# A change to a kernel

A Trainium2 kernel in raw Bass. Each change is traced through the code before it is run; then its result is given, and at the end why.

## The kernel

This version passes the check below. Parts that the changes do not touch are left out, as marked.

~~~python
import itertools
from contextlib import ExitStack
import concourse.bass as bass
import numpy as np
from concourse import mybir
F32 = mybir.dt.float32
F32R = mybir.dt.float32r
I32 = mybir.dt.int32
U32 = mybir.dt.uint32
ALU = mybir.AluOpType
ACT = mybir.ActivationFunctionType
AXIS = mybir.AxisListType
P = 128
B = 512
E = 128
T = 26
V = 12500
NF = T + 1
NUM_DENSE, PAD_DENSE = 13, 16
TILE = 128
TILES = B // TILE
HALF = 64
HALVES = B // HALF
QUAD = 32
GROUP = P // QUAD
BOTTOM = [(1, 4), (4, 2), (2, 1)]
N_BOTTOM = sum(mt for _, mt in BOTTOM)
BIAS_COLS = [sum(mt for _, mt in BOTTOM[:n]) for n in range(len(BOTTOM))]
GATHERS = T // 2
BANK_GATHERS = [4, 4, 4, 1]
BANKS = len(BANK_GATHERS)
BANK_AT = [sum(BANK_GATHERS[:j]) for j in range(BANKS)]
BANK_FEATURE = [NF - 2 * sum(BANK_GATHERS[:j + 1]) for j in range(BANKS)]
TWICE = 5
TWICE_AT = NF - TWICE
KT = 3
SLOTS = KT * GROUP
LATE = GROUP - 1
QUAD_ORDER = [LATE, 0, 1, 2]
TOP = [(KT, 1024), (8, 1024), (8, 512), (4, 256)]
WIDE = 512
GROUPS = [(0, 0), (0, 1), (1, 0), (1, 1), (2, 0), (3, 0)]
SPLIT_GROUPS = 5
GROUP_TILES = [TOP[layer][0] for layer, _ in GROUPS[:SPLIT_GROUPS]]
GROUP_AT = [sum(GROUP_TILES[:g]) for g in range(SPLIT_GROUPS)]
SPLIT = sum(GROUP_TILES)
TOP_BIAS = 1536
CHUNK = 8
CHUNKS = HALF // (GROUP * CHUNK)
PLAIN = 2 * KT
PIECES = SPLIT + 2
STAGES = 4
ROW_RING = 14
def piece_of(g, k):
    p = GROUP_AT[g] + k
    return p if p < PLAIN else p + 2
def products(kt):
    out = []
    for first in range(0, kt, 4):
        ks = range(first, min(first + 4, kt))
        for k in ks:
            out += [(k, "hi", "hi"), (k, "hi", "lo")]
        out += [(k, "lo", "hi") for k in ks]
    return out
def order():
    work = []
    def bottom(*groups):
        work.extend(("bottom", i) for i in groups)
    def bank(k, j):
        if k < HALVES:
            work.append(("bank", k * BANKS + j))
    def first(k):
        if k < HALVES:
            work.append(("first", k))
    def piece(*pieces):
        work.extend(("piece", p) for p in pieces)
    def chunk(k, c):
        if k < HALVES:
            work.append(("chunk", k * CHUNKS + c))
    def place(k):
        if k < HALVES:
            work.append(("place", k))
    def plain(b):
        work.extend(("plain", b, g) for g in range(2))
    bottom(0, 1, 2)
    piece(0)
    bottom(3)
    piece(1, 2)
    bottom(4)
    bank(0, 0)
    piece(3, 4)
    bottom(5)
    piece(5, 6, 7)
    bottom(6)
    bank(0, 1)
    work.append(("halve",))
    first(0)
    first(1)
    bank(0, 2)
    bank(0, 3)
    plain(0)
    piece(8, 9)
    chunk(0, 0)
    chunk(0, 1)
    place(0)
    plain(1)
    piece(10)
    bank(1, 0)
    plain(2)
    piece(11, 12)
    plain(3)
    piece(13, 14)
    bank(1, 1)
    piece(15, 16, 17)
    bank(1, 2)
    bank(1, 3)
    chunk(1, 0)
    chunk(1, 1)
    place(1)
    piece(18, 19)
    bank(2, 0)
    for b in range(TILES):
        def mm(g, start=0, end=None):
            n = len(products(TOP[GROUPS[g][0]][0]))
            end = n if end is None else end
            work.append(("mm", b, g, start, end))
            if end == n:
                work.append(("take", b, g))
        def turn(g):
            work.append(("turn", b, g))
        def low(g):
            work.append(("low", b, g))
        early = b == 0
        k0, k1 = 2 * b + 2, 2 * b + 3
        mm(0)
        if early:
            piece(20, 21)
        mm(1, 0, 4)
        turn(0)
        mm(1, 4)
        low(0)
        bank(k0, 1)
        if early:
            piece(22, 23)
        mm(2, 0, 4)
        turn(1)
        mm(2, 4, 12)
        low(1)
        mm(2, 12)
        first(k0)
        bank(k0, 2)
        bank(k0, 3)
        if early:
            piece(24, 25)
        mm(3, 0, 4)
        turn(2)
        mm(3, 4, 12)
        low(2)
        if early:
            piece(26, 27)
        chunk(k0, 0)
        chunk(k0, 1)
        place(k0)
        mm(3, 12)
        bank(k1, 0)
        if early:
            piece(28, 29, 30, 31)
        mm(4, 0, 4)
        turn(3)
        mm(4, 4, 12)
        low(3)
        bank(k1, 1)
        first(k1)
        mm(4, 12)
        bank(k1, 2)
        bank(k1, 3)
        chunk(k1, 0)
        turn(4)
        chunk(k1, 1)
        place(k1)
        bank(k1 + 1, 0)
        mm(5)
    return work
def dlrm(nc, cat, dense, emb, bottom_w, top_w, top_w3, biases, bias0, bias12, bias3, last_w, last_bias, identity, s_mask, out):
    work = order()
    turns = [x for x in work if x[0] in ("bank", "turn")]
    turn_at = {x: n for n, x in enumerate(turns)}
    accs = [("bottom", i) for i in range(N_BOTTOM)] + [x for x in work if x[0] == "plain"] + [x for x in work if x[0] == "take"]
    acc_at = {x: n for n, x in enumerate(accs)}
    N_PLAIN = 2 * TILES
    def dve_takes(n):
        return sum(x[0] == "plain" or x[0] == "take" and x[2] < 5 for x in accs[:n])
    def turned_tops(b, g):
        return b * 5 + g + 1
    def split_tops(b, g):
        return b * 4 + g + 1
    ctx = ExitStack()
    with ctx:
        def sb(name, shape, dt=F32):
            return ctx.enter_context(nc.sbuf_tensor(name, shape, dt))
        def sem(name):
            return ctx.enter_context(nc.semaphore(name))
# ... lines 203 to 208 left out
        bias = sb("bias", [P, N_BOTTOM])
        bias_top = sb("bias_top", [P, TOP_BIAS])
        last_bias_all = sb("last_bias_all", [P, 1])
        score = sb("score", [P, 1])
        logits = sb("logits", [P, TILES])
        w_hi = sb("w_hi", [P, SPLIT, WIDE], F32R)
        w_lo = sb("w_lo", [P, SPLIT, WIDE], F32R)
# ... lines 216 to 220 left out
        pairs = sb("pairs", [P, KT, HALF])
# ... lines 222 to 225 left out
        bias3_all = staged[:, 2, 0:256]
        last_all = staged[:, 2, 256:512]
        with nc.sbuf_tensor("w_bottom", [P, 14 * P], F32) as w_bottom, nc.sbuf_tensor("plain", [P, 2, B], F32) as plain, \
                nc.sbuf_tensor("bottom_hi", [P, B], F32R) as bottom_hi, nc.sbuf_tensor("bottom_lo", [P, B], F32R) as bottom_lo, \
                nc.sbuf_tensor("bias0_all", [P, 1024], F32) as bias0_all, \
                nc.sbuf_tensor("wrap", [P, HALVES * GATHERS], F32) as wrap, \
                nc.sbuf_tensor("row_f", [P, HALVES * GATHERS], F32) as row_f:
            with nc.sbuf_tensor("hidden", [P, 4, B], F32) as hidden:
                pass
            with nc.sbuf_tensor("wb_hi", [P, 2, WIDE], F32R) as wb_hi, nc.sbuf_tensor("wb_lo", [P, 2, WIDE], F32R) as wb_lo:
                pass
        drained = sb("drained", [P, 2, WIDE])
        xt2 = sb("xt2", [P, 4, TILE])
        xt_hi, xt_lo = [], []
        for n in range(2):
            xt_hi.append(sb(f"xt{n}_hi", [P, 8, TILE], F32R))
            xt_lo.append(sb(f"xt{n}_lo", [P, 8, TILE], F32R))
        product = drained[:, 0, 0:256]
        turned = ctx.enter_context(nc.psum_tensor("turned", [P, 2, 4, P], F32))
        dots_ps = ctx.enter_context(nc.psum_tensor("dots_ps", [P, 2, CHUNK, P], F32))
        acc = ctx.enter_context(nc.psum_tensor("acc", [P, 2, B], F32))
# ... lines 247 to 259 left out
        group_done = sem("group_done")
        act_taken, dve_taken = sem("act_taken"), sem("dve_taken")
        turned_done = sem("turned_done")
        act_moved, dve_moved = sem("act_moved"), sem("dve_moved")
# ... lines 264 to 266 left out
        a_placed, b_placed = sem("a_placed"), sem("b_placed")
        pairs_hi_ready, pairs_lo_ready = sem("pairs_hi_ready"), sem("pairs_lo_ready")
        x_hi_ready, x_lo_ready = sem("x_hi_ready"), sem("x_lo_ready")
        last_step = sem("last_step")
        bottom_at = [sum(kt * mt * P for kt, mt in BOTTOM[:n]) for n in range(len(BOTTOM) + 1)]
        bottom_groups = [(layer, m) for layer, (_, mt) in enumerate(BOTTOM) for m in range(mt)]
        def moves(u):
            k, j = divmod(u, BANKS)
            return k * (BANKS // 2) + j // 2 + 1
# ... lines 276 to 279 left out
        def half_samples(k):
            return slice(k % 2 * HALF, k % 2 * HALF + HALF)
        block = ctx.enter_context(nc.Block())
        @block.sync
        def _(sp):
# ... lines 285 to 294 left out
            for p in range(PIECES):
# ... lines 296 to 299 left out
                if p == 5:
                    sp.dma_start(bias0_all[:, :], bias0.partition_broadcast(P)).then_inc(bias0_loaded, 16)
                    sp.dma_start(mask[:, :], s_mask).then_inc(mask_loaded, 16)
                if p == 16:
                    sp.dma_start(bias_top[:, :], bias12.partition_broadcast(P)).then_inc(bias_top_loaded, 16)
            sp.wait_ge(w_lo_ready, PIECES - 2)
            sp.dma_start(w3, top_w3).then_inc(w3_loaded, 16)
            sp.wait_ge(w_lo_ready, PIECES - 1)
            sp.dma_start(bias3_all, bias3.partition_broadcast(P)).then_inc(last_loaded, 16)
# ... lines 309 to 315 left out
        def _(pool):
# ... lines 317 to 320 left out
            for k in range(HALVES):
                for j in range(BANKS):
                    for n in range(BANK_GATHERS[j]):
                        c = k * GATHERS + BANK_AT[j] + n
                        if c >= ROW_RING:
                            h, g = divmod(c - ROW_RING, GATHERS)
                            held = max(i for i in range(BANKS) if BANK_AT[i] <= g)
                            pool.wait_ge(turned_done, turn_at["bank", h * BANKS + held] + 1)
                        pool.indirect_dma_start(
                            rows[:, c % ROW_RING, :], None, emb,
                            bass.IndirectOffsetOnAxis(ap=row_index[:, c:c + 1], axis=0),
                        ).then_inc(gathered[k * BANKS + j], 16)
        @block.tensor
        def _(pe):
            def acc_free(n):
                if n < 2:
                    return
                held = accs[n - 2]
                if held[0] == "bottom":
                    pe.wait_ge(act_taken, n - 1)
                elif held[0] == "take" and held[2] == 5:
                    pe.wait_ge(last_step, 4 * held[1] + 1)
                else:
                    pe.wait_ge(dve_taken, dve_takes(n - 1))
            def turned_wait(n):
                if n < 2:
                    return
                what, *held = turns[n - 2]
                if what == "bank":
                    pe.wait_ge(dve_moved if held[0] % 2 else act_moved, moves(*held))
                elif held[1] < 4:
                    pe.wait_ge(x_lo_ready, split_tops(*held))
                else:
                    pe.wait_ge(x_hi_ready, turned_tops(*held))
            def bottom(i):
                layer, m = bottom_groups[i]
                kt = BOTTOM[layer][0]
                parts = PAD_DENSE if layer == 0 else P
                pe.wait_ge(bottom_loaded[layer], 16)
                if layer == 0:
                    pe.wait_ge(dense_loaded, 16)
                acc_free(i)
                for k in range(kt):
                    if m == 0 and layer > 0:
                        pe.wait_ge(act_taken, bottom_groups.index((layer - 1, k)) + 1)
                    at = bottom_at[layer] + (m * kt + k) * P
                    x = x_dense if layer == 0 else hidden[:, k, :] if layer == 1 else plain[:, k, :]
                    mm = pe.matmul(acc[:, i % 2, :], w_bottom[0:parts, at:at + P], x, start=k == 0, stop=k == kt - 1)
                mm.then_inc(group_done, 1)
            def plain_part(b, g):
                n = acc_at["plain", b, g]
                acc_free(n)
                pe.wait_ge(bottom_hi_ready, 1)
                pe.wait_ge(bottom_lo_ready, 1)
                pe.wait_ge(w_lo_ready, PLAIN + g + 1)
                x = slice(b * TILE, (b + 1) * TILE)
                pe.matmul(acc[:, n % 2, :], bottom_hi[:, x], wb_hi[:, g, :], start=True, stop=False)
                pe.matmul(acc[:, n % 2, :], bottom_hi[:, x], wb_lo[:, g, :], start=False, stop=False)
                pe.matmul(acc[:, n % 2, :], bottom_lo[:, x], wb_hi[:, g, :], start=False, stop=True).then_inc(group_done, 1)
            def bank(u):
                k, j = divmod(u, BANKS)
                n = turn_at["bank", u]
                pe.wait_ge(gathered[u], 16 * BANK_GATHERS[j])
                if u == 0:
                    pe.wait_ge(ident_loaded, 16)
                turned_wait(n)
                for g in range(BANK_GATHERS[j]):
                    c = k * GATHERS + BANK_AT[j] + g
                    tr = pe.transpose(turned[:, n % 2, g, :], rows[:, c % ROW_RING, :], ident[:, :])
                tr.then_inc(turned_done, 1)
            def chunk(n):
                k, c = divmod(n, CHUNKS)
                if c == 0:
                    pe.wait_ge(act_moved, moves(k * BANKS + 2))
                    pe.wait_ge(dve_moved, moves(k * BANKS + 3))
                    pe.wait_ge(first_moved, k + 1)
                if n >= 2:
                    pe.wait_ge(act_dot, n - 1)
                    pe.wait_ge(dve_dot, n - 1)
                for x in range(CHUNK):
                    i = c * CHUNK + x
                    mm = pe.matmul(dots_ps[:, n % 2, x, 0:GROUP * NF],
                                   feats[:, k % 2, i, :, :].rearrange("p s f -> p (s f)"), feats[:, k % 2, i, :, 0:NF],
                                   start=True, stop=True)
                mm.then_inc(chunk_done, 1)
            def mm(b, g, start, end):
                layer, part = GROUPS[g]
                n = acc_at["take", b, g]
                steps = products(TOP[layer][0])
                if start == 0:
                    acc_free(n)
# ... lines 412 to 438 left out
                if end == len(steps):
                    op.then_inc(group_done, 1)
            def turn(b, g):
                n = turn_at["turn", b, g]
                pe.wait_ge(dve_taken, dve_takes(acc_at["take", b, g] + 1))
                turned_wait(n)
                for m in range(4):
                    tr = pe.transpose(turned[:, n % 2, m, :], drained[:, (b * 5 + g) % 2, m * P:(m + 1) * P], ident[:, :])
                tr.then_inc(turned_done, 1)
            for what, *n in work:
                if what == "bottom":
                    bottom(*n)
                elif what == "plain":
                    plain_part(*n)
                elif what == "bank":
                    bank(*n)
                elif what == "chunk":
                    chunk(*n)
                elif what == "mm":
                    mm(*n)
                elif what == "turn":
                    turn(*n)
        @block.scalar
        def _(act):
            def bottom(i):
                layer, m = bottom_groups[i]
                act.wait_ge(group_done, i + 1)
                if i == 0:
                    act.wait_ge(bias_loaded, 16)
                to = hidden[:, m, :] if layer == 0 else plain[:, m, :] if layer == 1 else bottom_full[:, :]
                nc.scalar.activation(to, acc[:, i % 2, :], ACT.Relu, bias=bias[:, i:i + 1]).then_inc(act_taken, 1)
            def halve():
                act.wait_ge(act_taken, N_BOTTOM)
                nc.scalar.copy(bottom_hi[:, :], bottom_full[:, :]).then_inc(bottom_hi_ready, 1)
            def piece(p):
                act.wait_ge(staged_loaded[p % STAGES], 16 * (p // STAGES + 1))
                if p == PLAIN:
                    act.wait_ge(group_done, BIAS_COLS[2])
                nc.scalar.copy(split_into(w_hi, wb_hi, p), staged[:, p % STAGES, :]).then_inc(w_hi_ready, 1)
            def bank(u):
                k, j = divmod(u, BANKS)
                if j % 2:
                    return
                n = turn_at["bank", u]
                if k >= 2:
                    act.wait_ge(chunk_done, (k - 1) * CHUNKS)
                act.wait_ge(turned_done, n + 1)
                w = BANK_GATHERS[j]
                f = BANK_FEATURE[j]
                source = turned[:, n % 2, 0:w, :].rearrange("d n (u s i) -> d (n u) s i", u=2, s=GROUP)
                to = feats[:, k % 2, :, :, :].rearrange("d i s n -> d n s i")
                op = nc.scalar.copy(to[:, f:f + 2 * w, :, :], source)
                if j == 0:
                    op = nc.scalar.copy(to[:, NF:QUAD, :, :], source[:, TWICE_AT - f:TWICE_AT - f + TWICE, :, :])
                op.then_inc(act_moved, 1)
            def chunk(n):
                k, c = divmod(n, CHUNKS)
                if c == 0 and k > 0:
                    act.wait_ge(b_placed, 6 * k)
                act.wait_ge(chunk_done, n + 1)
                for s in range(2):
                    op = nc.scalar.copy(dot[0:QUAD, :, s, c * CHUNK:(c + 1) * CHUNK],
                                        dots_ps[QUAD * s:QUAD * s + QUAD, n % 2, :, s * NF:(s + 1) * NF].rearrange("p i c -> p c i"))
                op.then_inc(act_dot, 1)
            def place(k):
                b = k // 2
                last = (k + 1) * CHUNKS
                act.wait_ge(act_dot, last)
                act.wait_ge(dve_dot, last)
                if k > 0:
                    act.wait_ge(pairs_hi_ready, k)
                    act.wait_ge(pairs_lo_ready, k)
                for q in QUAD_ORDER:
                    nc.scalar.copy(pairs[QUAD * q:QUAD * q + QUAD, :, :],
                                   dot[0:QUAD, q * KT:(q + 1) * KT, :, :].rearrange("p t s i -> p t (s i)")).then_inc(a_placed, 1)
                act.wait_ge(b_placed, 6 * (k + 1))
                if b > 0:
                    act.wait_ge(group_done, acc_at["take", b - 1, 1] + 1)
                nc.scalar.copy(pairs_hi[:, :, half_samples(k)], pairs[:, :, :]).then_inc(pairs_hi_ready, 1)
            def turn(b, g):
                n = turn_at["turn", b, g]
                act.wait_ge(turned_done, n + 1)
                source = turned[:, n % 2, :, :].rearrange("p m i -> p (m i)")
                if g == 4:
                    op = nc.scalar.activation(xt2[:, :, :].rearrange("p m i -> p (m i)"), source, ACT.Relu)
                else:
                    layer, part = GROUPS[g]
                    op = nc.scalar.activation(xt_hi[layer][:, part * 4:part * 4 + 4, :].rearrange("p m i -> p (m i)"), source,
                                              ACT.Relu)
                op.then_inc(x_hi_ready, 1)
            for what, *n in work:
                if what == "bottom":
                    bottom(*n)
                elif what == "halve":
                    halve()
                elif what == "piece":
                    piece(*n)
                elif what == "bank":
                    bank(*n)
                elif what == "chunk":
                    chunk(*n)
                elif what == "place":
                    place(*n)
                elif what == "turn":
                    turn(*n)
        @block.vector
        def _(dve):
            def indices():
                dve.wait_ge(cat_loaded, 16)
                nc.vector.tensor_scalar(wrap[:, :], cat_i[:, :], 0.0, float(V), ALU.is_lt, ALU.mult).then_inc(index_step, 1)
                dve.wait_ge(index_step, 1)
                nc.vector.scalar_tensor_tensor(out=row_f[:, :], in0=cat_i[:, :], scalar=float(V - 1), in1=wrap[:, :],
                                               op0=ALU.min, op1=ALU.add).then_inc(index_step, 1)
                dve.wait_ge(base_ready, 2)
                dve.wait_ge(index_step, 2)
                nc.vector.scalar_tensor_tensor(out=row_index[:, :], in0=row_f[:, :], scalar=0.0, in1=table_base[:, :],
                                               op0=ALU.max, op1=ALU.add).then_inc(index_step, 1)
            def halve():
                dve.wait_ge(bottom_hi_ready, 1)
                nc.vector.tensor_tensor(bottom_lo[:, :], bottom_full[:, :], bottom_hi[:, :].bitcast(F32), ALU.subtract)\
                  .then_inc(bottom_lo_ready, 1)
            def plain_part(b, g):
                n = acc_at["plain", b, g]
                if b == 0 and g == 0:
                    dve.wait_ge(bias0_loaded, 16)
                dve.wait_ge(group_done, n + 1)
                nc.vector.tensor_tensor(partial[:, b, g, :], acc[:, n % 2, :], bias0_all[:, g * WIDE:(g + 1) * WIDE], ALU.add)\
                  .then_inc(dve_taken, 1)
            def piece(p):
                dve.wait_ge(w_hi_ready, p + 1)
                nc.vector.tensor_tensor(split_into(w_lo, wb_lo, p), staged[:, p % STAGES, :],
                                        split_into(w_hi, wb_hi, p).bitcast(F32), ALU.subtract).then_inc(w_lo_ready, 1)
            def first(k):
                if k >= 2:
                    dve.wait_ge(chunk_done, (k - 1) * CHUNKS)
                dve.wait_ge(act_taken, N_BOTTOM)
                nc.vector.tensor_copy(feats[:, k % 2, :, :, 0].rearrange("d i s -> d s i"),
                                      bottom_full[:, k * HALF:(k + 1) * HALF].rearrange("d (s i) -> d s i", s=GROUP))\
                  .then_inc(first_moved, 1)
            def bank(u):
                k, j = divmod(u, BANKS)
                if j % 2 == 0:
                    return
                n = turn_at["bank", u]
                if k >= 2:
                    dve.wait_ge(chunk_done, (k - 1) * CHUNKS)
                dve.wait_ge(turned_done, n + 1)
                w = BANK_GATHERS[j]
                f = BANK_FEATURE[j]
                nc.vector.tensor_copy(feats[:, k % 2, :, :, f:f + 2 * w].rearrange("d i s n -> d n s i"),
                                      turned[:, n % 2, 0:w, :].rearrange("d n (u s i) -> d (n u) s i", u=2, s=GROUP))\
                  .then_inc(dve_moved, 1)
            def chunk(n):
                k, c = divmod(n, CHUNKS)
                if c == 0 and k > 0:
                    dve.wait_ge(b_placed, 6 * k)
                dve.wait_ge(chunk_done, n + 1)
                for s in range(2, GROUP):
                    op = nc.vector.tensor_copy(
                        dot[0:QUAD, :, s, c * CHUNK:(c + 1) * CHUNK],
                        dots_ps[QUAD * s:QUAD * s + QUAD, n % 2, :, s * NF:(s + 1) * NF].rearrange("p i c -> p c i"))
                op.then_inc(dve_dot, 1)
            def place(k):
# ... lines 602 to 608 left out
                for n, q in enumerate(QUAD_ORDER):
                    dve.wait_ge(a_placed, GROUP * k + n + 1)
                    take_where(q, q * KT, SLOTS + q * KT).then_inc(b_placed, 1)
                    if q == LATE:
                        dve.wait_ge(b_placed, 6 * k + 1)
                        take_where(q, SLOTS, 2 * SLOTS).then_inc(b_placed, 1)
                dve.wait_ge(b_placed, 6 * k + 5)
                nc.vector.memset(pairs[0:1, 0, :], 0.0).then_inc(b_placed, 1)
                dve.wait_ge(pairs_hi_ready, k + 1)
                nc.vector.tensor_tensor(pairs_lo[:, :, half_samples(k)], pairs[:, :, :],
                                        pairs_hi[:, :, half_samples(k)].bitcast(F32), ALU.subtract).then_inc(pairs_lo_ready, 1)
            def take(b, g):
                n = acc_at["take", b, g]
                dve.wait_ge(group_done, n + 1)
                if g < 5:
                    m = b * 5 + g
                    if m >= 2:
                        v, e = divmod(m - 2, 5)
                        dve.wait_ge(turned_done, turn_at["turn", v, e] + 1)
                    if m == 0:
                        dve.wait_ge(dve_taken, N_PLAIN)
                    if m == 2:
                        dve.wait_ge(bias_top_loaded, 16)
                    if g == 0 and b > 0:
                        dve.wait_ge(last_step, 4 * b)
                    add = partial[:, b, g, :] if g < 2 else bias_top[:, (g - 2) * WIDE:(g - 1) * WIDE]
                    nc.vector.tensor_tensor(drained[:, m % 2, :], acc[:, n % 2, :], add, ALU.add).then_inc(dve_taken, 1)
                    return
                if b == 0:
                    dve.wait_ge(last_loaded, 48)
                dve.wait_ge(turned_done, turn_at["turn", b, 4] + 1)
                nc.vector.tensor_tensor(product, acc[:, n % 2, 0:256], bias3_all, ALU.add).then_inc(last_step, 1)
                dve.wait_ge(last_step, 4 * b + 1)
                nc.vector.scalar_tensor_tensor(out=product, in0=product, scalar=0.0, in1=last_all, op0=ALU.max, op1=ALU.mult)\
                  .then_inc(last_step, 1)
                dve.wait_ge(last_step, 4 * b + 2)
                nc.vector.tensor_reduce(score[:, :], product, AXIS.X, ALU.add).then_inc(last_step, 1)
                dve.wait_ge(last_step, 4 * b + 3)
                nc.vector.tensor_tensor(logits[:, b:b + 1], score[:, :], last_bias_all[:, :], ALU.add).then_inc(last_step, 1)
            def low(b, g):
                layer, part = GROUPS[g]
                n = turn_at["turn", b, g]
                dve.wait_ge(x_hi_ready, turned_tops(b, g))
                m = slice(part * 4, part * 4 + 4)
                nc.vector.scalar_tensor_tensor(out=xt_lo[layer][:, m, :].rearrange("p m i -> p (m i)"),
                                               in0=turned[:, n % 2, :, :].rearrange("p m i -> p (m i)"), scalar=0.0,
                                               in1=xt_hi[layer][:, m, :].rearrange("p m i -> p (m i)").bitcast(F32),
                                               op0=ALU.max, op1=ALU.subtract).then_inc(x_lo_ready, 1)
            nc.vector.memset(x_dense, 0.0).then_inc(zeroed, 1)
            indices()
            for what, *n in work:
                if what == "halve":
                    halve()
                elif what == "plain":
                    plain_part(*n)
                elif what == "piece":
                    piece(*n)
                elif what == "first":
                    first(*n)
                elif what == "bank":
                    bank(*n)
                elif what == "chunk":
                    chunk(*n)
                elif what == "place":
                    place(*n)
                elif what == "take":
                    take(*n)
                elif what == "low":
                    low(*n)
def table_of(feature):
    j = max(range(BANKS), key=lambda i: BANK_FEATURE[i] <= feature)
    return 2 * BANK_AT[j] + feature - BANK_FEATURE[j]
# ... lines 681 to 722 left out
def by_input_tile(w):
    return w.reshape(-1, P, w.shape[1]).transpose(1, 0, 2).reshape(P, -1)
def kernel(**inputs):
# ... lines 726 to 730 left out
    def dram(name, x):
        arrays[name] = np.ascontiguousarray(x)
        return nc.dram_tensor(name, x.shape, mybir.dt.from_np(x.dtype), kind="ExternalInput").ap()
# ... lines 734 to 737 left out
    pieces = []
    for layer, part in GROUPS[:SPLIT_GROUPS]:
# ... lines 740 to 742 left out
    top_w = np.concatenate(pieces, axis=1)
    bw0 = np.zeros((P, BOTTOM[0][1] * P), np.float32)
    bw0[0:PAD_DENSE] = a["bw0"]
    bottom_w = np.concatenate([bw0, by_output_tile(a["bw1"], 4), by_output_tile(a["bw2"], 2)], axis=1)
    biases = [a["bb0"], a["bb1"], a["bb2"]]
    cat = a["r_cat_features"].reshape(HALVES, HALF, GATHERS, 2).transpose(3, 1, 0, 2).reshape(P, HALVES * GATHERS)
# ... lines 749 to 754 left out
        dram("top_w3", by_input_tile(a["tw3"])),
# ... lines 756 to 764 left out
    out = nc.dram_tensor("out", (B, 1), F32, kind="ExternalOutput").ap()
# ... lines 766 to 769 left out
~~~

## The check

Each version is built for the chip and then run in the instruction-level simulator with its race detector on. The run must end, and the outputs must be finite and agree with the reference within bounds. A version can fail by a data race, a semaphore race, a deadlock, NaN or inf, wrong values, a read of memory that it has not written, or a refusal by the build. The simulator fills memory that was never written with NaN and refuses most reads of bytes that still belong to an earlier tile.

## Change 1, to the kernel above

~~~diff
--- before.py
+++ after.py
@@ -62,134 +62,21 @@
             out += [(k, "hi", "hi"), (k, "hi", "lo")]
         out += [(k, "lo", "hi") for k in ks]
     return out
-def order():
-    work = []
-    def bottom(*groups):
-        work.extend(("bottom", i) for i in groups)
-    def bank(k, j):
-        if k < HALVES:
-            work.append(("bank", k * BANKS + j))
-    def first(k):
-        if k < HALVES:
-            work.append(("first", k))
-    def piece(*pieces):
-        work.extend(("piece", p) for p in pieces)
-    def chunk(k, c):
-        if k < HALVES:
-            work.append(("chunk", k * CHUNKS + c))
-    def place(k):
-        if k < HALVES:
-            work.append(("place", k))
-    def plain(b):
-        work.extend(("plain", b, g) for g in range(2))
-    bottom(0, 1, 2)
-    piece(0)
-    bottom(3)
-    piece(1, 2)
-    bottom(4)
-    bank(0, 0)
-    piece(3, 4)
-    bottom(5)
-    piece(5, 6, 7)
-    bottom(6)
-    bank(0, 1)
-    work.append(("halve",))
-    first(0)
-    first(1)
-    bank(0, 2)
-    bank(0, 3)
-    plain(0)
-    piece(8, 9)
-    chunk(0, 0)
-    chunk(0, 1)
-    place(0)
-    plain(1)
-    piece(10)
-    bank(1, 0)
-    plain(2)
-    piece(11, 12)
-    plain(3)
-    piece(13, 14)
-    bank(1, 1)
-    piece(15, 16, 17)
-    bank(1, 2)
-    bank(1, 3)
-    chunk(1, 0)
-    chunk(1, 1)
-    place(1)
-    piece(18, 19)
-    bank(2, 0)
+TURNS = (
+    "bank0 bank1 bank2 bank3 bank4 bank5 bank6 bank7 bank8 bank9 turn0.0 bank10 bank11 turn0.1 bank12 bank13 "
+    "turn0.2 bank14 bank15 turn0.3 bank16 bank17 turn0.4 bank18 bank19 turn1.0 bank20 turn1.1 bank21 bank22 bank23 "
+    "turn1.2 bank24 turn1.3 bank25 bank26 bank27 turn1.4 turn2.0 bank28 bank29 turn2.1 bank30 bank31 turn2.2 "
+    "turn2.3 turn2.4 turn3.0 turn3.1 turn3.2 turn3.3 turn3.4 "
+).split()
+def dlrm(nc, cat, dense, emb, bottom_w, top_w, top_w3, biases, bias0, bias12, bias3, last_w, last_bias, identity, s_mask, out):
+    turn_at = {x: n for n, x in enumerate(TURNS)}
+    accs = [("bottom", i) for i in range(N_BOTTOM)] + [("part", b, g) for b in range(TILES) for g in range(2)] + [("top", 0, 0)]
     for b in range(TILES):
-        def mm(g, start=0, end=None):
-            n = len(products(TOP[GROUPS[g][0]][0]))
-            end = n if end is None else end
-            work.append(("mm", b, g, start, end))
-            if end == n:
-                work.append(("take", b, g))
-        def turn(g):
-            work.append(("turn", b, g))
-        def low(g):
-            work.append(("low", b, g))
-        early = b == 0
-        k0, k1 = 2 * b + 2, 2 * b + 3
-        mm(0)
-        if early:
-            piece(20, 21)
-        mm(1, 0, 4)
-        turn(0)
-        mm(1, 4)
-        low(0)
-        bank(k0, 1)
-        if early:
-            piece(22, 23)
-        mm(2, 0, 4)
-        turn(1)
-        mm(2, 4, 12)
-        low(1)
-        mm(2, 12)
-        first(k0)
-        bank(k0, 2)
-        bank(k0, 3)
-        if early:
-            piece(24, 25)
-        mm(3, 0, 4)
-        turn(2)
-        mm(3, 4, 12)
-        low(2)
-        if early:
-            piece(26, 27)
-        chunk(k0, 0)
-        chunk(k0, 1)
-        place(k0)
-        mm(3, 12)
-        bank(k1, 0)
-        if early:
-            piece(28, 29, 30, 31)
-        mm(4, 0, 4)
-        turn(3)
-        mm(4, 4, 12)
-        low(3)
-        bank(k1, 1)
-        first(k1)
-        mm(4, 12)
-        bank(k1, 2)
-        bank(k1, 3)
-        chunk(k1, 0)
-        turn(4)
-        chunk(k1, 1)
-        place(k1)
-        bank(k1 + 1, 0)
-        mm(5)
-    return work
-def dlrm(nc, cat, dense, emb, bottom_w, top_w, top_w3, biases, bias0, bias12, bias3, last_w, last_bias, identity, s_mask, out):
-    work = order()
-    turns = [x for x in work if x[0] in ("bank", "turn")]
-    turn_at = {x: n for n, x in enumerate(turns)}
-    accs = [("bottom", i) for i in range(N_BOTTOM)] + [x for x in work if x[0] == "plain"] + [x for x in work if x[0] == "take"]
+        accs += [("top", b, g) for g in range(1, 5)] + [("top", b + 1, 0)] * (b + 1 < TILES) + [("top", b, 5)]
     acc_at = {x: n for n, x in enumerate(accs)}
     N_PLAIN = 2 * TILES
     def dve_takes(n):
-        return sum(x[0] == "plain" or x[0] == "take" and x[2] < 5 for x in accs[:n])
+        return sum(x[0] == "part" or x[0] == "top" and x[2] < 5 for x in accs[:n])
     def turned_tops(b, g):
         return b * 5 + g + 1
     def split_tops(b, g):
@@ -209,6 +96,7 @@
         bias = sb("bias", [P, N_BOTTOM])
         bias_top = sb("bias_top", [P, TOP_BIAS])
         last_bias_all = sb("last_bias_all", [P, 1])
+        product = sb("product", [P, 256])
         score = sb("score", [P, 1])
         logits = sb("logits", [P, TILES])
         w_hi = sb("w_hi", [P, SPLIT, WIDE], F32R)
@@ -240,7 +128,6 @@
         for n in range(2):
             xt_hi.append(sb(f"xt{n}_hi", [P, 8, TILE], F32R))
             xt_lo.append(sb(f"xt{n}_lo", [P, 8, TILE], F32R))
-        product = drained[:, 0, 0:256]
         turned = ctx.enter_context(nc.psum_tensor("turned", [P, 2, 4, P], F32))
         dots_ps = ctx.enter_context(nc.psum_tensor("dots_ps", [P, 2, CHUNK, P], F32))
         acc = ctx.enter_context(nc.psum_tensor("acc", [P, 2, B], F32))
@@ -300,7 +187,7 @@
                 if p == 5:
                     sp.dma_start(bias0_all[:, :], bias0.partition_broadcast(P)).then_inc(bias0_loaded, 16)
                     sp.dma_start(mask[:, :], s_mask).then_inc(mask_loaded, 16)
-                if p == 16:
+                if p == 22:
                     sp.dma_start(bias_top[:, :], bias12.partition_broadcast(P)).then_inc(bias_top_loaded, 16)
             sp.wait_ge(w_lo_ready, PIECES - 2)
             sp.dma_start(w3, top_w3).then_inc(w3_loaded, 16)
@@ -325,7 +212,7 @@
                         if c >= ROW_RING:
                             h, g = divmod(c - ROW_RING, GATHERS)
                             held = max(i for i in range(BANKS) if BANK_AT[i] <= g)
-                            pool.wait_ge(turned_done, turn_at["bank", h * BANKS + held] + 1)
+                            pool.wait_ge(turned_done, turn_at[f"bank{h * BANKS + held}"] + 1)
                         pool.indirect_dma_start(
                             rows[:, c % ROW_RING, :], None, emb,
                             bass.IndirectOffsetOnAxis(ap=row_index[:, c:c + 1], axis=0),
@@ -338,20 +225,23 @@
                 held = accs[n - 2]
                 if held[0] == "bottom":
                     pe.wait_ge(act_taken, n - 1)
-                elif held[0] == "take" and held[2] == 5:
+                elif held[0] == "top" and held[2] == 5:
                     pe.wait_ge(last_step, 4 * held[1] + 1)
                 else:
                     pe.wait_ge(dve_taken, dve_takes(n - 1))
             def turned_wait(n):
                 if n < 2:
                     return
-                what, *held = turns[n - 2]
-                if what == "bank":
-                    pe.wait_ge(dve_moved if held[0] % 2 else act_moved, moves(*held))
-                elif held[1] < 4:
-                    pe.wait_ge(x_lo_ready, split_tops(*held))
+                held = TURNS[n - 2]
+                if held.startswith("bank"):
+                    u = int(held[4:])
+                    pe.wait_ge(dve_moved if u % 2 else act_moved, moves(u))
+                    return
+                b, g = map(int, held[4:].split("."))
+                if g < 4:
+                    pe.wait_ge(x_lo_ready, split_tops(b, g))
                 else:
-                    pe.wait_ge(x_hi_ready, turned_tops(*held))
+                    pe.wait_ge(x_hi_ready, turned_tops(b, g))
             def bottom(i):
                 layer, m = bottom_groups[i]
                 kt = BOTTOM[layer][0]
@@ -367,8 +257,8 @@
                     x = x_dense if layer == 0 else hidden[:, k, :] if layer == 1 else plain[:, k, :]
                     mm = pe.matmul(acc[:, i % 2, :], w_bottom[0:parts, at:at + P], x, start=k == 0, stop=k == kt - 1)
                 mm.then_inc(group_done, 1)
-            def plain_part(b, g):
-                n = acc_at["plain", b, g]
+            def bottom_part(b, g):
+                n = acc_at["part", b, g]
                 acc_free(n)
                 pe.wait_ge(bottom_hi_ready, 1)
                 pe.wait_ge(bottom_lo_ready, 1)
@@ -379,7 +269,7 @@
                 pe.matmul(acc[:, n % 2, :], bottom_lo[:, x], wb_hi[:, g, :], start=False, stop=True).then_inc(group_done, 1)
             def bank(u):
                 k, j = divmod(u, BANKS)
-                n = turn_at["bank", u]
+                n = turn_at[f"bank{u}"]
                 pe.wait_ge(gathered[u], 16 * BANK_GATHERS[j])
                 if u == 0:
                     pe.wait_ge(ident_loaded, 16)
@@ -403,9 +293,9 @@
                                    feats[:, k % 2, i, :, :].rearrange("p s f -> p (s f)"), feats[:, k % 2, i, :, 0:NF],
                                    start=True, stop=True)
                 mm.then_inc(chunk_done, 1)
-            def mm(b, g, start, end):
+            def top(b, g, start, end):
                 layer, part = GROUPS[g]
-                n = acc_at["take", b, g]
+                n = acc_at["top", b, g]
                 steps = products(TOP[layer][0])
                 if start == 0:
                     acc_free(n)
@@ -439,25 +329,35 @@
                 if end == len(steps):
                     op.then_inc(group_done, 1)
             def turn(b, g):
-                n = turn_at["turn", b, g]
-                pe.wait_ge(dve_taken, dve_takes(acc_at["take", b, g] + 1))
+                n = turn_at[f"turn{b}.{g}"]
+                pe.wait_ge(dve_taken, dve_takes(acc_at["top", b, g] + 1))
                 turned_wait(n)
                 for m in range(4):
                     tr = pe.transpose(turned[:, n % 2, m, :], drained[:, (b * 5 + g) % 2, m * P:(m + 1) * P], ident[:, :])
                 tr.then_inc(turned_done, 1)
-            for what, *n in work:
-                if what == "bottom":
-                    bottom(*n)
-                elif what == "plain":
-                    plain_part(*n)
-                elif what == "bank":
-                    bank(*n)
-                elif what == "chunk":
-                    chunk(*n)
-                elif what == "mm":
-                    mm(*n)
-                elif what == "turn":
-                    turn(*n)
+            bottom(0); bottom(1); bottom(2); bottom(3); bank(0); bottom(4)
+            bank(1); bottom(5); bank(2); bottom(6); bank(3); chunk(0)
+            chunk(1); bank(4); bottom_part(0, 0); bottom_part(0, 1); bottom_part(1, 0); bank(5)
+            bottom_part(1, 1); bottom_part(2, 0); bank(6); bottom_part(2, 1); bottom_part(3, 0); bank(7)
+            bottom_part(3, 1); chunk(2); chunk(3); bank(8); bank(9); top(0, 0, 0, 9)
+            top(0, 1, 0, 4); top(0, 1, 4, 9); turn(0, 0); bank(10); top(0, 2, 0, 4); top(0, 2, 4, 12)
+            bank(11); turn(0, 1); chunk(4); bank(12); chunk(5); top(0, 2, 12, 24)
+            bank(13); top(0, 3, 0, 4); top(0, 3, 4, 12); turn(0, 2); top(0, 3, 12, 24); bank(14)
+            bank(15); top(0, 4, 0, 4); top(0, 4, 4, 12); turn(0, 3); chunk(6); bank(16)
+            chunk(7); top(0, 4, 12, 24); bank(17); top(1, 0, 0, 9); turn(0, 4); bank(18)
+            top(0, 5, 0, 4); bank(19); turn(1, 0); top(1, 1, 0, 4); top(1, 1, 4, 9); top(1, 2, 0, 4)
+            chunk(8); bank(20); turn(1, 1); chunk(9); top(1, 2, 4, 12); bank(21)
+            top(1, 2, 12, 24); top(1, 3, 0, 4); top(1, 3, 4, 12); bank(22); bank(23); top(1, 3, 12, 24)
+            turn(1, 2); chunk(10); bank(24); turn(1, 3); chunk(11); top(1, 4, 0, 4)
+            top(1, 4, 4, 12); bank(25); top(1, 4, 12, 24); top(2, 0, 0, 9); bank(26); bank(27)
+            chunk(12); turn(1, 4); turn(2, 0); chunk(13); bank(28); top(1, 5, 0, 4)
+            top(2, 1, 0, 4); top(2, 1, 4, 9); bank(29); top(2, 2, 0, 4); top(2, 2, 4, 12); turn(2, 1)
+            bank(30); top(2, 2, 12, 24); bank(31); top(2, 3, 0, 4); turn(2, 2); chunk(14)
+            chunk(15); top(2, 3, 4, 12); top(2, 3, 12, 24); top(2, 4, 0, 4); top(2, 4, 4, 12); turn(2, 3)
+            top(2, 4, 12, 24); top(3, 0, 0, 9); turn(2, 4); turn(3, 0); top(2, 5, 0, 4); top(3, 1, 0, 4)
+            top(3, 1, 4, 9); top(3, 2, 0, 4); top(3, 2, 4, 12); turn(3, 1); top(3, 2, 12, 24); top(3, 3, 0, 4)
+            top(3, 3, 4, 12); turn(3, 2); top(3, 3, 12, 24); top(3, 4, 0, 4); top(3, 4, 4, 12); turn(3, 3)
+            top(3, 4, 12, 24); turn(3, 4); top(3, 5, 0, 4)
         @block.scalar
         def _(act):
             def bottom(i):
@@ -467,7 +367,7 @@
                     act.wait_ge(bias_loaded, 16)
                 to = hidden[:, m, :] if layer == 0 else plain[:, m, :] if layer == 1 else bottom_full[:, :]
                 nc.scalar.activation(to, acc[:, i % 2, :], ACT.Relu, bias=bias[:, i:i + 1]).then_inc(act_taken, 1)
-            def halve():
+            def split_bottom():
                 act.wait_ge(act_taken, N_BOTTOM)
                 nc.scalar.copy(bottom_hi[:, :], bottom_full[:, :]).then_inc(bottom_hi_ready, 1)
             def piece(p):
@@ -479,7 +379,7 @@
                 k, j = divmod(u, BANKS)
                 if j % 2:
                     return
-                n = turn_at["bank", u]
+                n = turn_at[f"bank{u}"]
                 if k >= 2:
                     act.wait_ge(chunk_done, (k - 1) * CHUNKS)
                 act.wait_ge(turned_done, n + 1)
@@ -501,7 +401,6 @@
                                         dots_ps[QUAD * s:QUAD * s + QUAD, n % 2, :, s * NF:(s + 1) * NF].rearrange("p i c -> p c i"))
                 op.then_inc(act_dot, 1)
             def place(k):
-                b = k // 2
                 last = (k + 1) * CHUNKS
                 act.wait_ge(act_dot, last)
                 act.wait_ge(dve_dot, last)
@@ -511,12 +410,14 @@
                 for q in QUAD_ORDER:
                     nc.scalar.copy(pairs[QUAD * q:QUAD * q + QUAD, :, :],
                                    dot[0:QUAD, q * KT:(q + 1) * KT, :, :].rearrange("p t s i -> p t (s i)")).then_inc(a_placed, 1)
+            def split(k):
+                b = k // 2
                 act.wait_ge(b_placed, 6 * (k + 1))
                 if b > 0:
-                    act.wait_ge(group_done, acc_at["take", b - 1, 1] + 1)
+                    act.wait_ge(group_done, acc_at["top", b - 1, 1] + 1)
                 nc.scalar.copy(pairs_hi[:, :, half_samples(k)], pairs[:, :, :]).then_inc(pairs_hi_ready, 1)
             def turn(b, g):
-                n = turn_at["turn", b, g]
+                n = turn_at[f"turn{b}.{g}"]
                 act.wait_ge(turned_done, n + 1)
                 source = turned[:, n % 2, :, :].rearrange("p m i -> p (m i)")
                 if g == 4:
@@ -526,21 +427,24 @@
                     op = nc.scalar.activation(xt_hi[layer][:, part * 4:part * 4 + 4, :].rearrange("p m i -> p (m i)"), source,
                                               ACT.Relu)
                 op.then_inc(x_hi_ready, 1)
-            for what, *n in work:
-                if what == "bottom":
-                    bottom(*n)
-                elif what == "halve":
-                    halve()
-                elif what == "piece":
-                    piece(*n)
-                elif what == "bank":
-                    bank(*n)
-                elif what == "chunk":
-                    chunk(*n)
-                elif what == "place":
-                    place(*n)
-                elif what == "turn":
-                    turn(*n)
+            bottom(0); bottom(1); piece(0); piece(1); bottom(2); piece(2)
+            bottom(3); bank(0); piece(3); piece(4); piece(5); bottom(4)
+            bottom(5); piece(6); bank(2); piece(7); piece(8); bottom(6)
+            split_bottom(); piece(9); piece(10); piece(11); chunk(0); piece(12)
+            chunk(1); bank(4); place(0); piece(13); split(0); piece(14)
+            piece(15); bank(6); piece(16); piece(17); chunk(2); chunk(3)
+            bank(8); place(1); piece(18); piece(19); split(1); piece(20)
+            piece(21); piece(22); piece(23); turn(0, 0); bank(10); piece(24)
+            piece(25); piece(26); piece(27); turn(0, 1); piece(28); chunk(4)
+            bank(12); chunk(5); place(2); piece(29); piece(30); piece(31)
+            split(2); turn(0, 2); bank(14); turn(0, 3); chunk(6); bank(16)
+            chunk(7); place(3); split(3); turn(0, 4); bank(18); turn(1, 0)
+            chunk(8); bank(20); turn(1, 1); chunk(9); place(4); split(4)
+            bank(22); turn(1, 2); chunk(10); bank(24); turn(1, 3); chunk(11)
+            place(5); split(5); bank(26); chunk(12); turn(1, 4); turn(2, 0)
+            chunk(13); bank(28); place(6); split(6); turn(2, 1); bank(30)
+            turn(2, 2); chunk(14); chunk(15); place(7); split(7); turn(2, 3)
+            turn(2, 4); turn(3, 0); turn(3, 1); turn(3, 2); turn(3, 3); turn(3, 4)
         @block.vector
         def _(dve):
             def indices():
@@ -553,12 +457,12 @@
                 dve.wait_ge(index_step, 2)
                 nc.vector.scalar_tensor_tensor(out=row_index[:, :], in0=row_f[:, :], scalar=0.0, in1=table_base[:, :],
                                                op0=ALU.max, op1=ALU.add).then_inc(index_step, 1)
-            def halve():
+            def split_bottom():
                 dve.wait_ge(bottom_hi_ready, 1)
                 nc.vector.tensor_tensor(bottom_lo[:, :], bottom_full[:, :], bottom_hi[:, :].bitcast(F32), ALU.subtract)\
                   .then_inc(bottom_lo_ready, 1)
-            def plain_part(b, g):
-                n = acc_at["plain", b, g]
+            def bottom_part(b, g):
+                n = acc_at["part", b, g]
                 if b == 0 and g == 0:
                     dve.wait_ge(bias0_loaded, 16)
                 dve.wait_ge(group_done, n + 1)
@@ -579,7 +483,7 @@
                 k, j = divmod(u, BANKS)
                 if j % 2 == 0:
                     return
-                n = turn_at["bank", u]
+                n = turn_at[f"bank{u}"]
                 if k >= 2:
                     dve.wait_ge(chunk_done, (k - 1) * CHUNKS)
                 dve.wait_ge(turned_done, n + 1)
@@ -612,42 +516,43 @@
                     if q == LATE:
                         dve.wait_ge(b_placed, 6 * k + 1)
                         take_where(q, SLOTS, 2 * SLOTS).then_inc(b_placed, 1)
-                dve.wait_ge(b_placed, 6 * k + 5)
-                nc.vector.memset(pairs[0:1, 0, :], 0.0).then_inc(b_placed, 1)
+                    if q == 0:
+                        dve.wait_ge(b_placed, 6 * k + n + 2)
+                        nc.vector.memset(pairs[0:1, 0, :], 0.0).then_inc(b_placed, 1)
+            def split(k):
                 dve.wait_ge(pairs_hi_ready, k + 1)
                 nc.vector.tensor_tensor(pairs_lo[:, :, half_samples(k)], pairs[:, :, :],
                                         pairs_hi[:, :, half_samples(k)].bitcast(F32), ALU.subtract).then_inc(pairs_lo_ready, 1)
             def take(b, g):
-                n = acc_at["take", b, g]
+                n = acc_at["top", b, g]
                 dve.wait_ge(group_done, n + 1)
                 if g < 5:
                     m = b * 5 + g
                     if m >= 2:
                         v, e = divmod(m - 2, 5)
-                        dve.wait_ge(turned_done, turn_at["turn", v, e] + 1)
+                        dve.wait_ge(turned_done, turn_at[f"turn{v}.{e}"] + 1)
                     if m == 0:
                         dve.wait_ge(dve_taken, N_PLAIN)
                     if m == 2:
                         dve.wait_ge(bias_top_loaded, 16)
-                    if g == 0 and b > 0:
-                        dve.wait_ge(last_step, 4 * b)
                     add = partial[:, b, g, :] if g < 2 else bias_top[:, (g - 2) * WIDE:(g - 1) * WIDE]
                     nc.vector.tensor_tensor(drained[:, m % 2, :], acc[:, n % 2, :], add, ALU.add).then_inc(dve_taken, 1)
                     return
                 if b == 0:
                     dve.wait_ge(last_loaded, 48)
-                dve.wait_ge(turned_done, turn_at["turn", b, 4] + 1)
-                nc.vector.tensor_tensor(product, acc[:, n % 2, 0:256], bias3_all, ALU.add).then_inc(last_step, 1)
+                else:
+                    dve.wait_ge(last_step, 4 * b)
+                nc.vector.tensor_tensor(product[:, :], acc[:, n % 2, 0:256], bias3_all, ALU.add).then_inc(last_step, 1)
                 dve.wait_ge(last_step, 4 * b + 1)
-                nc.vector.scalar_tensor_tensor(out=product, in0=product, scalar=0.0, in1=last_all, op0=ALU.max, op1=ALU.mult)\
+                nc.vector.scalar_tensor_tensor(out=product[:, :], in0=product[:, :], scalar=0.0, in1=last_all, op0=ALU.max, op1=ALU.mult)\
                   .then_inc(last_step, 1)
                 dve.wait_ge(last_step, 4 * b + 2)
-                nc.vector.tensor_reduce(score[:, :], product, AXIS.X, ALU.add).then_inc(last_step, 1)
+                nc.vector.tensor_reduce(score[:, :], product[:, :], AXIS.X, ALU.add).then_inc(last_step, 1)
                 dve.wait_ge(last_step, 4 * b + 3)
                 nc.vector.tensor_tensor(logits[:, b:b + 1], score[:, :], last_bias_all[:, :], ALU.add).then_inc(last_step, 1)
-            def low(b, g):
+            def turn(b, g):
                 layer, part = GROUPS[g]
-                n = turn_at["turn", b, g]
+                n = turn_at[f"turn{b}.{g}"]
                 dve.wait_ge(x_hi_ready, turned_tops(b, g))
                 m = slice(part * 4, part * 4 + 4)
                 nc.vector.scalar_tensor_tensor(out=xt_lo[layer][:, m, :].rearrange("p m i -> p (m i)"),
@@ -656,25 +561,29 @@
                                                op0=ALU.max, op1=ALU.subtract).then_inc(x_lo_ready, 1)
             nc.vector.memset(x_dense, 0.0).then_inc(zeroed, 1)
             indices()
-            for what, *n in work:
-                if what == "halve":
-                    halve()
-                elif what == "plain":
-                    plain_part(*n)
-                elif what == "piece":
-                    piece(*n)
-                elif what == "first":
-                    first(*n)
-                elif what == "bank":
-                    bank(*n)
-                elif what == "chunk":
-                    chunk(*n)
-                elif what == "place":
-                    place(*n)
-                elif what == "take":
-                    take(*n)
-                elif what == "low":
-                    low(*n)
+            piece(0); piece(1); piece(2); piece(3); piece(4); piece(5)
+            bank(1); piece(6); piece(7); bank(3); piece(8); first(0)
+            split_bottom(); first(1); piece(9); piece(10); chunk(0); piece(11)
+            chunk(1); first(2); bottom_part(0, 0); place(0); bank(5); split(0)
+            bottom_part(0, 1); bottom_part(1, 0); piece(12); bottom_part(1, 1); bottom_part(2, 0); piece(13)
+            bottom_part(2, 1); bank(7); bottom_part(3, 0); bottom_part(3, 1); piece(14); piece(15)
+            chunk(2); piece(16); chunk(3); first(3); piece(17); place(1)
+            piece(18); piece(19); split(1); bank(9); piece(20); take(0, 0)
+            piece(21); piece(22); take(0, 1); piece(23); turn(0, 0); piece(24)
+            piece(25); piece(26); bank(11); piece(27); turn(0, 1); piece(28)
+            chunk(4); chunk(5); first(4); place(2); take(0, 2); split(2)
+            bank(13); piece(29); piece(30); turn(0, 2); piece(31); take(0, 3)
+            bank(15); turn(0, 3); chunk(6); chunk(7); first(5); place(3)
+            take(0, 4); split(3); bank(17); take(1, 0); take(0, 5); turn(1, 0)
+            bank(19); take(1, 1); chunk(8); chunk(9); turn(1, 1); first(6)
+            place(4); bank(21); take(1, 2); split(4); bank(23); take(1, 3)
+            turn(1, 2); chunk(10); chunk(11); turn(1, 3); first(7); place(5)
+            bank(25); split(5); take(1, 4); take(2, 0); bank(27); chunk(12)
+            turn(2, 0); chunk(13); place(6); take(1, 5); take(2, 1); split(6)
+            bank(29); turn(2, 1); take(2, 2); bank(31); turn(2, 2); chunk(14)
+            chunk(15); place(7); split(7); take(2, 3); turn(2, 3); take(2, 4)
+            take(3, 0); turn(3, 0); take(2, 5); take(3, 1); turn(3, 1); take(3, 2)
+            turn(3, 2); take(3, 3); turn(3, 3); take(3, 4); take(3, 5)
 def table_of(feature):
     j = max(range(BANKS), key=lambda i: BANK_FEATURE[i] <= feature)
     return 2 * BANK_AT[j] + feature - BANK_FEATURE[j]
~~~

### Trace

1. The hunks, in order.
- `order()` goes. `TURNS` names the users of PSUM `turned`; `accs` is built by formula for PSUM `acc`.
- `product` gets its own SBUF tensor, [P, 256] fp32, instead of `drained[:, 0, 0:256]`.
- The `bias_top` DMA moves from p == 16 to p == 22.
- The pool and PE lookups use string keys, and `acc_free`/`turned_wait` are rewritten.
- PE, ACT and DVE get three separate hand-written call lists.
- ACT and DVE `place` are divided into `place` and `split`. The memset of `pairs[0:1, 0, :]` moves right after q == 0.
- `take` loses the `last_step` wait for g == 0 and the `turned_done` wait for g == 5. It gains `last_step >= 4*b` for g == 5, b > 0.

2. `TURNS` against the PE list. PE issues bank0..bank9, turn 0.0, bank10, bank11, turn 0.1, bank12, bank13, turn 0.2, and so on. The middle reads turn 1.0, bank20, turn 1.1, bank21, 22, 23, turn 1.2, bank24, turn 1.3, bank25, 26, 27, turn 1.4, turn 2.0. The end is turn 2.2..2.4 and 3.0..3.4. All 52 entries agree, so `n` equals the count on `turned_done`. For reference, turn 0.0 = 10, bank20 = 26, turn 1.4 = 37, turn 3.4 = 51.

3. `accs` against PE. Bottoms are 0..6, parts 7..14, top(0,0) = 15, (0,1)..(0,4) = 16..19, (1,0) = 20, (0,5) = 21, (1,1) = 22, (2,0) = 26, (1,5) = 27, (3,0) = 32, (2,5) = 33, (3,5) = 38. PE issues (1,0) before (0,5), (2,0) before (1,5), (3,0) before (2,5), and no two groups are open at once. DVE takes follow the same order, so `dve_takes` counts correctly. n = 23 has `held` = (0,5) and waits `last_step` 1; n = 22 has `held` = (1,0) and waits `dve_takes(21)`.

4. Is the count `end` right? `products(3)` has 9 steps and `products(8)` has 24: 0-4, 4-12, 12-24 tile it. For g = 5, `products(4)` has 12, while PE calls `top(b, 5, 0, 4)`. The printed tail, `if end == len(steps): op.then_inc(group_done, 1)`, would give no increment if g == 5 reached it. The body between is left out and unchanged. `xt2` is a single fp32 tensor with no low half, so this layer cannot use the 12 hi/lo products. It needs four fp32 matmuls and a branch of its own, which the 4 fits. Whether that branch increments and returns by itself is not printed; this stays a risk and not a finding.

5. Early deadlock trace. ACT piece p needs SP's load, which seems to need `w_lo_ready` p - 3.
- ACT pieces 3..5 follow bank(0). DVE runs pieces 0..5, then bank(1). PE bank(1) follows bottom(4), which needs `act_taken` 4, met by ACT bottom(3).
- ACT piece(6) waits `group_done` 6, so hidden's readers (bottoms 4 and 5) are finished before wb_hi overwrites it. PE bottom(5) is preceded only by bank(1), which has no slot wait.
- PE bottom(6) needs `act_taken` 6, and ACT bottom(5) precedes bank(2).
- ACT piece(17) needs `w_lo_ready` 14; DVE piece(13) comes before its `bottom_part(2,1)`.
- PE `bottom_part(1,0)`, n = 9, waits `dve_taken` 1, given before DVE place(0). ACT place(0) needs `dve_dot` 2, given earlier by DVE chunk(1). DVE split(0) waits `pairs_hi_ready` 1; ACT is behind only piece(13), whose `w_lo_ready` 10 is met. No cycle.

6. Middle trip. ACT piece(27) needs `w_lo_ready` 24, given by DVE piece(23) before its turn(0,0). PE bank11 waits `x_lo_ready` 1, given before DVE piece(24). DVE take(0,2) precedes split(2); PE top(0,2,12,24) needs `x_lo_ready` 2, and turn(0,1) ran earlier. DVE turn(1,0) stands before bank(19) although PE issues bank19 first: turn 1.0 (n = 25) waits bank18 on ACT, not bank19. DVE chunk(9) stands before turn(1,1); PE turn(1,1) waits take(1,1) and `x_lo_ready` 5, both already given. PE bank22 waits `x_lo_ready` 6, which DVE turn(1,1) gives before take(1,2).

7. Late trip. ACT split(6) waits `group_done` 29 for top(2,1). PE reaches it after top(1,5), whose slot top(1,4) was taken and whose input came from ACT turn(1,4), ahead of split(6). DVE take(2,1) precedes split(6). bank29 waits DVE turn(2,0), already past. turn 2.2 waits ACT bank30, which follows turn(2,1). ACT split(7) precedes turn(2,3), and DVE split(7) precedes take(2,3). After that take, turn, take alternate to take(3,4), take(3,5). The list completes.

8. Pieces run 0..31 in order on both engines. `bias_top` at p = 22 is loaded before `take(0,2)`, which waits 16, and only DVE reads it.

9. Moved memset. Per k, `b_placed` goes: LATE +1, wait 6k+1, LATE +2, q = 0 +3, then `wait_ge(b_placed, 6 * k + n + 2)` with n = 1, that is 6k+3. The memset gives +4, q = 1 +5, q = 2 +6. Does a later placement overwrite partition 0? ACT writes `pairs[QUAD * q:QUAD * q + QUAD]`, partitions 32 and up for the remaining q; `take_where` is not printed but takes the same q. ACT's own copy for q = 0 precedes through `a_placed`. ACT split still waits for all six, and chunk's `b_placed` 6k still covers every reader of `dot`.

10. Removed waits. With `product` no longer inside `drained`, take g == 0 keeps only the wait on turn m-2, which covers slot m % 2. The g == 5 wait on turn(b,4) protected that same alias. The new `last_step` 4b orders the writes of `product` and `score` after all reads of tile b-1. The Trainium skill warns that adjacent VectorE operations with a read-after-write need a semaphore; waits 4b+1, 4b+2 and 4b+3 remain.

11. Reuse of the xt buffers. ACT turn(b,0) writes xt0 after top(b,0), and its old readers top(b-1,2) and (b-1,3) stand earlier on PE: (1,3) before (2,0). xt1 is rewritten after top(b,2), later than top(b-1,4). xt2 is rewritten by turn(b,4) after top(b-1,5): (1,5) before turn(2,4), (2,5) before turn(3,4). The skill's TensorE page gives matmuls in-order completion, and `turned_done` carries that to ACT. `pairs_hi` keeps the wait for top(b-1,1). The region shared with `w_bottom`, `plain` and `bias0_all` is first rewritten after `dve_taken` 8, hence after every part.

12. feats reuse. first(2) now runs before place(0) but waits `chunk_done` 2; first(7) waits 12 and stands after DVE chunk(11). PE chunk(12) needs `first_moved` 7, ACT bank 26 and DVE bank 27, all issued earlier. Gathers wait on `turned_done` for a bank well behind: c = 14 needs bank0 only.

13. PSUM banks. A `turned` slot is 512 fp32, one bank. ACT and DVE `turn` on it are ordered by `x_hi_ready`. In `dots_ps`, ACT reads partitions 0-63 and DVE 64-127, so the quadrants differ. Space grows by 1024 bytes per partition; the total cannot be formed because several allocations are left out.

14. Weighing. No certain fault is found. The riskiest new access is the separate `product`, closed by `dve.wait_ge(last_step, 4 * b)`. The remaining doubts are the unseen end of the g = 5 path, where a hang would come first, and 1 KiB of SBUF. The forecast is a pass.

Verdict before the run: it passes the check (chance of passing: 84 in 100).

### Result

The version passed the check. It also gave the right result on a Trainium2 chip.

## Why change 1 passed

A near version deadlocked:

~~~text
DeadlockException: Deadlock detected!
simulate(): machine quiescent with 17 timeline(s) still parked — deadlock:
  core 0 I-1659: parked on SemWait { wait: SyncWait { sync_type: semaphore, id: 159, ant_name: Some("turned_done"), wait_mode: sem_ge_imm, wait_value: Some(7), wait_reg: None }, receive_overhead_ns: 8 }
  core 0 I-1973: parked on SemWait { wait: SyncWait { sync_type: semaphore, id: 159, ant_name: Some("turned_done"), wait_mode: sem_ge_imm, wait_value: Some(6), wait_reg: None }, receive_overhead_ns: 7 }
[cut]
~~~

From that version to this one (the hunks that bear on the fault; 2 others are left out):

~~~diff
--- before.py
+++ after.py
@@ -338,22 +338,22 @@
             bottom(0); bottom(1); bottom(2); bottom(3); bank(0); bottom(4)
             bank(1); bottom(5); bank(2); bottom(6); bank(3); chunk(0)
-            chunk(1); bank(4); bottom_part(0, 0); bottom_part(0, 1); bottom_part(1, 0); bottom_part(1, 1)
-            bottom_part(2, 0); bank(5); bottom_part(2, 1); bottom_part(3, 0); bottom_part(3, 1); bank(6)
-            bank(7); chunk(2); chunk(3); bank(8); top(0, 0, 0, 9); bank(9)
-            top(0, 1, 0, 4); top(0, 1, 4, 9); turn(0, 0); top(0, 2, 0, 4); bank(10); turn(0, 1)
-            top(0, 2, 4, 12); bank(11); top(0, 2, 12, 24); bank(12); chunk(4); turn(0, 2)
-            chunk(5); top(0, 3, 0, 4); bank(13); top(0, 3, 4, 12); top(0, 3, 12, 24); bank(14)
-            top(0, 4, 0, 4); bank(15); top(0, 4, 4, 12); turn(0, 3); chunk(6); chunk(7)
-            bank(16); top(0, 4, 12, 24); bank(17); turn(0, 4); top(1, 0, 0, 9); top(0, 5, 0, 4)
-            turn(1, 0); bank(18); top(1, 1, 0, 4); top(1, 1, 4, 9); bank(19); top(1, 2, 0, 4)
-            turn(1, 1); chunk(8); chunk(9); bank(20); top(1, 2, 4, 12); top(1, 2, 12, 24)
-            bank(21); top(1, 3, 0, 4); turn(1, 2); top(1, 3, 4, 12); top(1, 3, 12, 24); bank(22)
-            bank(23); top(1, 4, 0, 4); top(1, 4, 4, 12); turn(1, 3); chunk(10); bank(24)
-            chunk(11); top(1, 4, 12, 24); bank(25); turn(1, 4); top(2, 0, 0, 9); bank(26)
-            top(1, 5, 0, 4); bank(27); turn(2, 0); top(2, 1, 0, 4); top(2, 1, 4, 9); top(2, 2, 0, 4)
-            bank(28); turn(2, 1); chunk(12); chunk(13); top(2, 2, 4, 12); bank(29)
-            top(2, 2, 12, 24); top(2, 3, 0, 4); bank(30); turn(2, 2); top(2, 3, 4, 12); bank(31)
-            top(2, 3, 12, 24); chunk(14); turn(2, 3); chunk(15); top(2, 4, 0, 4); top(2, 4, 4, 12)
-            top(2, 4, 12, 24); turn(2, 4); top(3, 0, 0, 9); top(2, 5, 0, 4); turn(3, 0); top(3, 1, 0, 4)
+            chunk(1); bank(4); bottom_part(0, 0); bottom_part(0, 1); bottom_part(1, 0); bank(5)
+            bottom_part(1, 1); bottom_part(2, 0); bank(6); bottom_part(2, 1); bottom_part(3, 0); bank(7)
+            bottom_part(3, 1); chunk(2); chunk(3); bank(8); bank(9); top(0, 0, 0, 9)
+            top(0, 1, 0, 4); top(0, 1, 4, 9); turn(0, 0); bank(10); top(0, 2, 0, 4); top(0, 2, 4, 12)
+            bank(11); turn(0, 1); chunk(4); bank(12); chunk(5); top(0, 2, 12, 24)
+            bank(13); top(0, 3, 0, 4); top(0, 3, 4, 12); turn(0, 2); top(0, 3, 12, 24); bank(14)
+            bank(15); top(0, 4, 0, 4); top(0, 4, 4, 12); turn(0, 3); chunk(6); bank(16)
+            chunk(7); top(0, 4, 12, 24); bank(17); top(1, 0, 0, 9); turn(0, 4); bank(18)
+            top(0, 5, 0, 4); bank(19); turn(1, 0); top(1, 1, 0, 4); top(1, 1, 4, 9); top(1, 2, 0, 4)
+            chunk(8); bank(20); turn(1, 1); chunk(9); top(1, 2, 4, 12); bank(21)
+            top(1, 2, 12, 24); top(1, 3, 0, 4); top(1, 3, 4, 12); bank(22); bank(23); top(1, 3, 12, 24)
+            turn(1, 2); chunk(10); bank(24); turn(1, 3); chunk(11); top(1, 4, 0, 4)
+            top(1, 4, 4, 12); bank(25); top(1, 4, 12, 24); top(2, 0, 0, 9); bank(26); bank(27)
+            chunk(12); turn(1, 4); turn(2, 0); chunk(13); bank(28); top(1, 5, 0, 4)
+            top(2, 1, 0, 4); top(2, 1, 4, 9); bank(29); top(2, 2, 0, 4); top(2, 2, 4, 12); turn(2, 1)
+            bank(30); top(2, 2, 12, 24); bank(31); top(2, 3, 0, 4); turn(2, 2); chunk(14)
+            chunk(15); top(2, 3, 4, 12); top(2, 3, 12, 24); top(2, 4, 0, 4); top(2, 4, 4, 12); turn(2, 3)
+            top(2, 4, 12, 24); top(3, 0, 0, 9); turn(2, 4); turn(3, 0); top(2, 5, 0, 4); top(3, 1, 0, 4)
             top(3, 1, 4, 9); top(3, 2, 0, 4); top(3, 2, 4, 12); turn(3, 1); top(3, 2, 12, 24); top(3, 3, 0, 4)
             top(3, 3, 4, 12); turn(3, 2); top(3, 3, 12, 24); top(3, 4, 0, 4); top(3, 4, 4, 12); turn(3, 3)
@@ -565,23 +565,23 @@
             bank(1); piece(6); piece(7); bank(3); piece(8); first(0)
             split_bottom(); first(1); piece(9); piece(10); chunk(0); piece(11)
-            chunk(1); first(2); bottom_part(0, 0); place(0); bottom_part(0, 1); split(0)
-            bank(5); bottom_part(1, 0); bottom_part(1, 1); bottom_part(2, 0); bottom_part(2, 1); bottom_part(3, 0)
-            bottom_part(3, 1); bank(7); piece(12); piece(13); piece(14); chunk(2)
-            piece(15); chunk(3); first(3); place(1); split(1); piece(16)
-            piece(17); piece(18); take(0, 0); bank(9); piece(19); take(0, 1)
-            turn(0, 0); piece(20); piece(21); piece(22); turn(0, 1); bank(11)
-            piece(23); piece(24); piece(25); take(0, 2); piece(26); chunk(4)
-            turn(0, 2); piece(27); chunk(5); bank(13); place(2); first(4)
-            piece(28); split(2); take(0, 3); piece(29); bank(15); piece(30)
-            piece(31); turn(0, 3); chunk(6); chunk(7); first(5); place(3)
+            chunk(1); first(2); bottom_part(0, 0); place(0); bank(5); split(0)
+            bottom_part(0, 1); bottom_part(1, 0); piece(12); bottom_part(1, 1); bottom_part(2, 0); piece(13)
+            bottom_part(2, 1); bank(7); bottom_part(3, 0); bottom_part(3, 1); piece(14); piece(15)
+            chunk(2); piece(16); chunk(3); first(3); piece(17); place(1)
+            piece(18); piece(19); split(1); bank(9); piece(20); take(0, 0)
+            piece(21); piece(22); take(0, 1); piece(23); turn(0, 0); piece(24)
+            piece(25); piece(26); bank(11); piece(27); turn(0, 1); piece(28)
+            chunk(4); chunk(5); first(4); place(2); take(0, 2); split(2)
+            bank(13); piece(29); piece(30); turn(0, 2); piece(31); take(0, 3)
+            bank(15); turn(0, 3); chunk(6); chunk(7); first(5); place(3)
             take(0, 4); split(3); bank(17); take(1, 0); take(0, 5); turn(1, 0)
-            take(1, 1); bank(19); turn(1, 1); chunk(8); chunk(9); first(6)
-            place(4); split(4); take(1, 2); bank(21); turn(1, 2); take(1, 3)
-            bank(23); turn(1, 3); chunk(10); chunk(11); first(7); place(5)
-            take(1, 4); split(5); bank(25); take(2, 0); take(1, 5); turn(2, 0)
-            bank(27); take(2, 1); chunk(12); turn(2, 1); chunk(13); place(6)
-            bank(29); split(6); take(2, 2); turn(2, 2); bank(31); take(2, 3)
-            chunk(14); turn(2, 3); chunk(15); place(7); split(7); take(2, 4)
-            take(3, 0); take(2, 5); turn(3, 0); take(3, 1); turn(3, 1); take(3, 2)
+            bank(19); take(1, 1); chunk(8); chunk(9); turn(1, 1); first(6)
+            place(4); bank(21); take(1, 2); split(4); bank(23); take(1, 3)
+            turn(1, 2); chunk(10); chunk(11); turn(1, 3); first(7); place(5)
+            bank(25); split(5); take(1, 4); take(2, 0); bank(27); chunk(12)
+            turn(2, 0); chunk(13); place(6); take(1, 5); take(2, 1); split(6)
+            bank(29); turn(2, 1); take(2, 2); bank(31); turn(2, 2); chunk(14)
+            chunk(15); place(7); split(7); take(2, 3); turn(2, 3); take(2, 4)
+            take(3, 0); turn(3, 0); take(2, 5); take(3, 1); turn(3, 1); take(3, 2)
             turn(3, 2); take(3, 3); turn(3, 3); take(3, 4); take(3, 5)
 def table_of(feature):
~~~

The change writes three call lists by hand, so each pair of in-order queues must agree wherever one waits for the other. It could most easily have broken where the bottom parts meet `bank(5)`.

The near version's PE issues `bottom_part(1, 1)`, `bottom_part(2, 0)`, then `bank(5)`. Part (2, 0) is n = 11 in `accs`. Its slot was held by part (1, 0), so `acc_free` waits for `dve_taken` 3. DVE has given 2, from parts (0, 0) and (0, 1), and stands at `bank(5)`, which waits for `turned_done` 6. Its `bottom_part(1, 0)`, the third take, comes after that. Neither queue moves.

The message shows waits for `turned_done` 6 and 7. By value these fit DVE `bank(5)` and ACT `bank(6)`, though the Pool's wait before gather c = 31 is also for 6. The PE side is cut from the message but follows from the lists.

The passing lists read `bottom_part(1, 0); bank(5)` on PE and `place(0); bank(5); split(0)` on DVE. Before `bank(5)`, PE needs only `dve_taken` 1, already given. `bank(7)` holds too: `bottom_part(3, 0)` needs `dve_taken` 5, and DVE's fifth take, (2, 0), precedes its `bank(7)`.

The deciding rule comes from the code's waits and the skill pages' in-order queues: nothing a queue waits for may sit behind a wait on that queue's own later work.

The trace in hindsight. The forecast was right. Step 5 came nearest: it closed `bottom_part(1,0)` at `dve_taken` 1, but stopped before parts (1, 1) and (2, 0). In the near version (1, 1) needs only `dve_taken` 2, which is given, and (2, 0) is the one that blocks.

Step 7, "take, turn, take alternate", is false: DVE has `take(2, 4); take(3, 0)` and `take(2, 5); take(3, 1)` side by side. Step 10, "keeps only the wait on turn m-2", is false: `dve.wait_ge(group_done, n + 1)` stands as well.

Step 4 guessed at the left-out g = 5 branch, and the pass settles that it signals. Parts of steps 6, 9 and 11 rest on unprinted lines. The pass also settles the space doubt of step 14, which ranked `product` above the list order.

To carry over. When one shared work list is replaced by separate lists per engine, check at each bank or part what the queue still waits for and whether the other queue gives it before its own wait on this one, including the two-slot `acc` reuse.
